# A change to a kernel

A Trainium2 kernel in Tile for eight cores. Each change is traced through the code before it is run; then its result is given, and at the end why.

## The inputs

From the reference program:

~~~python
kernel_name = 'mk_adaln_ffn_d1_seqx_r4_00b0e8'
~~~

The reference program's inputs, by name, type and shape, before any split over the cores:

~~~text
x: bfloat16 [32, 64, 1024]
cond_128: bfloat16 [32, 128]
fside_S_0: bfloat16 [64]
L0_cond_weight: bfloat16 [64, 16, 9]
L0_cond_c_weight: bfloat16 [64, 128]
L0_ffn_W: bfloat16 [1024, 1024]
L0_ffn_b: bfloat16 [1024]
L0_ffn_A: bfloat16 [4, 8, 1024]
L0_ffn_Bm: bfloat16 [4, 1024, 8]
L0_ffn_Wr: bfloat16 [4, 1024]
~~~

## The kernel

This version passes the check below.

~~~python
import numpy as np
import ml_dtypes
import concourse.bass as bass
from concourse import mybir
from concourse.libnrt import (
    PhysicalAddress,
    get_dma_mask_from_physical,
    logical_to_physical_core_id,
)
BF = mybir.dt.bfloat16
F32 = mybir.dt.float32
ACTF = mybir.ActivationFunctionType
ALU = mybir.AluOpType
AX = mybir.AxisListType
POOL = mybir.EngineType.Pool
SP = mybir.EngineType.SP
L = 1024
LB = 1032
GROUPS = [list(range(8))]
NARM = 256
CW = 256
def input_shard_spec():
    pair = ("core_a", "core_b")
    every = ("core_a", "core_b", "hbm")
    return {
        "x": (pair, None, None),
        "cond_128": (every, None),
        "L0_ffn_W": ("hbm", None),
        "L0_ffn_b": ("hbm",),
        "L0_ffn_Bm": (None, "hbm", None),
    }
def route(arm, rank):
    dst = logical_to_physical_core_id(
        arm.logical - arm.logical % 8 + rank, arm.node_id_4, trn_type="TRN2")
    pa = PhysicalAddress.from_phys(dst)
    return dict(pid=pa.pnc, routing_id=pa.rid,
                dma_engine_mask=get_dma_mask_from_physical(arm.pa.phys, dst))
def kernel(tc, ins, outs):
    with tc.manual_schedule():
        build(tc, ins, outs)
def build(tc, ins, outs):
    nc = tc.nc
    x, cond, side = ins["x"], ins["cond_128"], ins["fside_S_0"]
    cw, ccw = ins["L0_cond_weight"], ins["L0_cond_c_weight"]
    W, b, A, Bm, Wr = (ins["L0_ffn_" + k] for k in ("W", "b", "A", "Bm", "Wr"))
    out = outs[0]
    consts = np.eye(128, dtype=np.float32)
    ctab = nc.inline_tensor(consts.astype(ml_dtypes.bfloat16), name="ctab")
    with tc.tile_pool(name="sb", bufs=1) as sb, \
            tc.tile_pool(name="ps", bufs=1, space=bass.MemoryType.PSUM) as ps:
        cst = sb.tile([128, 128], BF, name="cst")
        wn = sb.tile([64, 144], BF, name="wn")
        xs = [sb.tile([128, 2, LB], BF, name=f"xs{t}") for t in range(2)]
        xr = [sb.tile([128, 2, 512], BF, name=f"xr{s}") for s in range(2)]
        sm = sb.tile([68, 128], BF, name="sm")
        srow = sb.tile([1, 64], BF, name="srow")
        ones = sb.tile([128, 128], BF, name="ones")
        ga_n = sb.tile([36, L], BF, name="ga_n")
        b_n = sb.tile([128, 4, 4, 8], BF, name="b_n")
        b_p = sb.tile([128, 4, 4, 8], BF, name="b_p")
        bt = sb.tile([128, 512], BF, name="bt")
        wnat = [sb.tile([128, L], BF, name=f"wnat{i}") for i in range(4)]
        WT = sb.tile([128, 8, 36 + 512], BF, name="WT")
        wz = sb.tile([128, 256], BF, name="wz")
        wd = sb.tile([64, 10, 16, 2], BF, name="wd")
        prp = [sb.tile([128, 128], BF, name=f"prp{i}") for i in range(4)]
        yT = [sb.tile([128, 8, 2, 2, 32], BF, name=f"yT{t}") for t in range(2)]
        yS = [sb.tile([128, 8, 128], BF, name=f"yS{t}") for t in range(2)]
        recv = [sb.tile([128, 8, CW], BF, name=f"rv{k}") for k in range(8)]
        nc.scalar.dma_start(out=wn[:], in_=cw.rearrange("o c k -> o (c k)"))
        nc.scalar.preload_act_table(ACTF.Exp)
        nc.gpsimd.dma_start(out=cst[:], in_=ctab[:, :])
        for t in range(2):
            flat = xs[t][:].rearrange("p n l -> p (n l)")
            for lo, hi in ((0, 4), (1027, LB + 4), (LB + 1027, 2 * LB)):
                nc.vector.memset(flat[:, lo:hi], 0.0)
        nc.vector.memset(wz[:], 0.0)
        nc.gpsimd.dma_start(out=sm[0:64, :], in_=ccw[:, :])
        nc.gpsimd.dma_start(out=sm[64:68, :], in_=cond[:, :])
        nc.vector.memset(ones[:], 1.0)
        nc.vector.memset(wd[:, 0, :, 0], 0.0)
        nc.vector.memset(wd[:, 9, :, 1], 0.0)
        nc.vector.memset(bt[:], 0.0)
        for i in range(4):
            nc.vector.memset(prp[i][:, 32:128], 0.0)
            nc.vector.memset(prp[i][:, 32:33], 1.0)
        def load_w(eng, i):
            eng.dma_start(out=wnat[i][:], in_=W[i * 128:(i + 1) * 128, :])
        def load_r(eng, h, s):
            g = h ^ s
            eng.dma_start(
                out=xr[s][:],
                in_=x[4 * g:4 * g + 4, :, h * 512:(h + 1) * 512]
                .rearrange("(t n) c l -> (n c) t l", t=2))
        def load_x(h, t, n):
            src = x[4 * h + 2 * t + n]
            nc.sync.dma_start(
                out=xs[t][:, n, 4:1027],
                in_=bass.AP(tensor=src.tensor, offset=src.offset,
                            ap=[[L, 64], [1, 2], [1, L - 1]]))
        for arm in tc.SwitchCoreId([SP], n=NARM):
            h = arm.logical % 2
            load_x(h, 0, 0)
            nc.sync.dma_start(out=srow[0:1, :], in_=side.rearrange("(a c) -> a c", a=1))
            nc.sync.dma_start(out=ga_n[32:36, :], in_=Wr[:, :])
            load_x(h, 0, 1)
            load_w(nc.sync, 0)
            load_w(nc.sync, 1)
            load_w(nc.sync, 2)
            load_w(nc.sync, 3)
            load_r(nc.sync, h, 0)
        nc.gpsimd.dma_start(out=ga_n[0:32, :], in_=A.rearrange("e r i -> (e r) i"))
        nc.gpsimd.dma_start(out=b_n[:], in_=Bm.rearrange("e (p j) r -> p e j r", j=4))
        with tc.collective(
            replica_groups=GROUPS, sems=14,
            shared_outs=[t_[:] for t_ in (*yS, *recv)],
        ) as cc:
            nc.gpsimd.dma_start(out=bt[32:33, :], in_=b.rearrange("(a c) -> a c", a=1))
            ident = cst[:, 0:128]
            def warm(n):
                misc = ps.tile([128, 256], F32, name="misc", tag="bank", bufs=8)
                for i in range(n):
                    nc.tensor.matmul(misc[:], wz[:, 0:128], wz[:], start=True, stop=True)
            warm(11)
            wv = wn[:].rearrange("o (c k) -> o k c", k=9)
            nc.vector.tensor_copy(wd[:, 1:10, :, 0], wv)
            nc.vector.tensor_copy(wd[:, 0:9, :, 1], wv)
            pw = [ps.tile([128, 5, 16], F32, name=f"pw{i}", tag="bank", bufs=8) for i in range(2)]
            for d in range(10):
                for q in range(4):
                    nc.tensor.matmul(
                        pw[d % 2][32 * q:32 * q + 32, d // 2, :],
                        wd[:, d].rearrange("o c s -> o (c s)"),
                        cst[0:64, 16 * q:16 * q + 16], start=True, stop=True)
            t2 = sb.tile([128, 6, 4, 16], BF, name="t2")
            def toeplitz(r):
                m0 = r // 2
                dst = t2[:, m0:m0 + 5, r, :]
                if r % 2 == 0:
                    nc.vector.tensor_copy(dst, pw[1][:])
                else:
                    nc.scalar.copy(dst, pw[0][:])
            smT = sb.tile([128, 68], BF, name="smT")
            beta = sb.tile([128, 4, 64], BF, name="beta")
            pb = ps.tile([128, 4, 64], F32, name="pb", tag="bank", bufs=8)
            def context():
                nc.tensor.matmul(
                    pb[:], ones[0:1, :], srow[:].unsqueeze(1).to_broadcast([1, 4, 64]),
                    start=True, stop=False, skip_group_check=True)
                pm = ps.tile([128, 68], BF, name="pm", tag="bank", bufs=8)
                nc.tensor.transpose(pm[:], sm[:], cst[0:68, 0:68])
                nc.vector.tensor_copy(smT[:], pm[:])
            def bias():
                for n in range(4):
                    nc.tensor.matmul(
                        pb[:, n, :], smT[:, 64 + n:65 + n].to_broadcast([128, 128]), smT[:, 0:64],
                        start=False, stop=True, skip_group_check=True)
                for t in range(2):
                    nc.vector.tensor_scalar_mul(
                        beta[:, 2 * t:2 * t + 2], pb[:, 2 * t:2 * t + 2], 1.0 / 32)
            prT = [sb.tile([128, 128], BF, name=f"prT{i}") for i in range(4)]
            def conv_half(t, hh):
                pc = [ps.tile([128, 4, 2, 16], F32, name=f"pc{q}", tag="bank", bufs=8)
                      for q in range(4)]
                rows = [slice(32 * q, 32 * q + 32) for q in range(4)]
                for n in range(2):
                    for m in (1, 2, 3, 4, 0, 5):
                        for q, row in enumerate(rows):
                            r0, r1 = (0, 2) if m == 0 else (2, 4) if m == 5 else (0, 4)
                            o = 512 * hh + 2 * m
                            nc.tensor.matmul(
                                pc[q][:, r0:r1, n, :], xs[t][row, n, o:o + 509:4],
                                t2[row, m, r0:r1, :],
                                start=(n == 0 and m == 1), stop=False, skip_group_check=True)
                for q, row in enumerate(rows):
                    nc.tensor.matmul(
                        pc[q][:], ones[row, :],
                        beta[row, 2 * t:2 * t + 2, 16 * q:16 * q + 16].unsqueeze(1)
                        .to_broadcast([32, 4, 2, 16]),
                        start=False, stop=True, skip_group_check=True)
                return pc
            def conv_evac(t, hh, pc):
                for q in range(4):
                    copy = nc.scalar.copy if q % 2 else nc.vector.tensor_copy
                    g = 16 * (q % 2)
                    copy(yT[t][:, 4 * hh:4 * hh + 4, :, q // 2, g:g + 16], pc[q][:])
            def pos(kt):
                o = 512 * (kt // 4) + kt % 4
                return slice(o, o + 509, 4)
            def wtrans(ot):
                halves = []
                for i in range(2):
                    pt = ps.tile([128, 4, 128], BF, name="ptw", tag="bank", bufs=8)
                    for kt in range(4):
                        nc.tensor.transpose(pt[:, kt, :], wnat[ot][:, pos(4 * i + kt)], ident)
                    halves.append(pt)
                return halves
            def wcopy(ot, i, pt, engine):
                dst = WT[:, 4 * i:4 * i + 4, 36 + 128 * ot:164 + 128 * ot]
                if engine is nc.scalar:
                    nc.scalar.copy(dst, pt[:])
                else:
                    nc.vector.tensor_copy(dst, pt[:])
            def router_weights():
                pg = ps.tile([128, 8, 36], BF, name="pga", tag="bank", bufs=8)
                for kt in range(8):
                    nc.tensor.transpose(pg[:, kt, :], ga_n[:, pos(kt)], cst[0:36, 0:36])
                nc.scalar.copy(WT[:, :, 0:36], pg[:])
            def lora_transpose():
                pbt = ps.tile([128, 128], BF, name="pbt", tag="bank", bufs=8)
                nc.tensor.transpose(pbt[:], b_p[:].rearrange("p j e r -> p (j e r)"), ident)
                return pbt
            def lora_copy(pbt):
                btv = bt[0:32, :].rearrange("k (p j) -> k j p", j=4)
                for j in range(4):
                    nc.scalar.activation(btv[:, j], pbt[32 * j:32 * j + 32, :], ACTF.Copy, scale=2.0)
            def ycol(tl, kt):
                t = tl // 2
                return yS[t][:, kt, :] if tl % 2 else yT[t][:, kt].rearrange("p n g c -> p (n g c)")
            def logits(tl):
                pg = ps.tile([128, 36], F32, name="pg", tag="bank", bufs=8)
                for kt in range(8):
                    nc.tensor.matmul(
                        pg[:], ycol(tl, kt), WT[:, kt, 0:36], start=(kt == 0), stop=(kt == 7))
                return pg
            def gates(tl, pg):
                nmx = sb.tile([128, 1], F32, name=f"nmx{tl}")
                nc.vector.tensor_reduce(
                    out=nmx[:], in_=pg[:, 32:36], axis=AX.X, op=ALU.max, negate=True)
                ex = sb.tile([128, 4], F32, name=f"ex{tl}")
                sme = sb.tile([128, 1], F32, name=f"sme{tl}")
                nc.scalar.activation(ex[:], pg[:, 32:36], ACTF.Exp, bias=nmx[:], accum_out=sme[:])
                return ex, sme
            def gates_rs(tl, pg, ex, sme):
                rs = sb.tile([128, 1], F32, name=f"rs{tl}")
                nc.vector.reciprocal(rs[:], sme[:])
                return tl, pg, ex, rs
            def gates_mul(tl, pg, ex, rs):
                nc.vector.scalar_tensor_tensor(
                    out=prp[tl][:, 0:32].rearrange("p (e r) -> p e r", e=4),
                    in0=pg[:, 0:32].rearrange("p (e r) -> p e r", e=4), scalar=rs[:],
                    in1=ex[:].unsqueeze(2).to_broadcast([128, 4, 8]), op0=ALU.mult, op1=ALU.mult)
            def gates_end(*g):
                gates_mul(*gates_rs(*g))
            def ptrans(tl, copy=nc.vector.tensor_copy):
                ppt = ps.tile([128, 128], BF, name="ppt", tag="bank", bufs=8)
                nc.tensor.transpose(ppt[:], prp[tl][:], ident)
                copy(prT[tl][:], ppt[:])
            acc = {}
            def base(k, between={}, split=False):
                tl, c = k % 4, k // 4
                po = ps.tile([128, CW], F32, name="po", tag="bank", bufs=8)
                w = CW // 2 if split else CW
                for i in range(8 * CW // w):
                    if i in between:
                        between[i]()
                    j, kt = i // 8 * w, i % 8
                    nc.tensor.matmul(
                        po[:, j:j + w], ycol(tl, kt),
                        WT[:, kt, 36 + c * CW + j:36 + c * CW + j + w],
                        start=(i == 0), stop=False, skip_group_check=True)
                acc[k] = po[:]
            def fin(k):
                tl, c = k % 4, k // 4
                po = acc.pop(k)
                sl = slice(c * CW, (c + 1) * CW)
                nc.tensor.matmul(po, prT[tl][:], bt[:, sl], start=False, stop=True,
                                 skip_group_check=True)
                nc.vector.tensor_tensor(
                    out=recv[k][:, 0, :], in0=po, in1=xr[tl % 2][:, tl // 2, sl], op=ALU.add)
            ov = out.rearrange("(p g t n) c l -> (n c) p g t l", g=2, t=2, n=2)
            def store(k, p0, p1):
                tl, c = k % 4, k // 4
                for h in range(2):
                    o = h * 512 + c * CW
                    nc.sync.dma_start(
                        out=ov[:, p0:p1, h ^ (tl % 2), tl // 2, o:o + CW],
                        in_=recv[k][:, 2 * p0 + h:2 * p1:2, :])
            late = {0: 10, 1: 11, 5: 12, 2: 13}
            def gather(arm, k):
                rank = arm.logical % 8
                if rank:
                    cc.remote_dma(
                        recv[k][:, rank, :], recv[k][:, 0, :],
                        remote_sem=cc.sems[late[k] if k in late and rank >= 4 else 2 + k],
                        **route(arm, 0))
                elif k in late:
                    cc.wait_inc(cc.sems[2 + k], 48, acquire=[recv[k][:, 1:4, :]])
                    store(k, 0, 2)
                    cc.wait_inc(cc.sems[late[k]], 32, acquire=[recv[k][:, 4:8, :]])
                    store(k, 2, 4)
                else:
                    cc.wait_inc(cc.sems[2 + k], 80, acquire=[recv[k][:, 1:8, :]])
                    store(k, 0, 4)
            def swap(arm, t):
                cc.remote_dma(
                    yS[t][:], yT[t][:].rearrange("p k n g c -> p k (n g c)"),
                    remote_sem=cc.sems[t], **route(arm, arm.logical % 8 ^ 1))
            def gathers(engines, ks, t=None, after=None):
                for arm in tc.SwitchCoreId(engines, n=NARM):
                    for k in ks:
                        gather(arm, k)
                        if k == after:
                            swap(arm, t)
                if t is not None:
                    cc.wait_inc(cc.sems[t], 16, acquire=[yS[t][:]])
            for r in (0, 2, 1, 3):
                toeplitz(r)
            context()
            warm(2)
            bias()
            warm(3)
            conv_evac(0, 0, conv_half(0, 0))
            router_weights()
            conv_evac(0, 1, conv_half(0, 1))
            nc.vector.memset(xs[1][:, :, 4:5], 0.0)
            for arm in tc.SwitchCoreId([SP], n=NARM):
                h = arm.logical % 2
                for n in range(2):
                    load_x(h, 1, n)
                load_r(nc.sync, h, 1)
            for arm in tc.SwitchCoreId([POOL], n=NARM):
                if arm.logical % 8 == 0:
                    cc.wait_entry_barrier(synchronizes=[])
                swap(arm, 0)
            cc.wait_inc(cc.sems[0], 16, acquire=[yS[0][:]])
            w0 = wtrans(0)
            nc.gpsimd.tensor_copy(b_p[:], b_n[:].rearrange("p e j r -> p j e r"))
            wcopy(0, 0, w0[0], nc.scalar)
            wcopy(0, 1, w0[1], nc.vector)
            w1 = wtrans(1)
            wcopy(1, 0, w1[0], nc.scalar)
            pg = logits(0)
            pbt = lora_transpose()
            wcopy(1, 1, w1[1], nc.vector)
            g = gates(0, pg)
            w2 = wtrans(2)
            wcopy(2, 0, w2[0], nc.scalar)
            lora_copy(pbt)
            gates_end(0, pg, *g)
            wcopy(2, 1, w2[1], nc.vector)
            base(0)
            ptrans(0)
            w3 = wtrans(3)
            wcopy(3, 0, w3[0], nc.vector)
            wcopy(3, 1, w3[1], nc.scalar)
            fin(0)
            g = {}
            def route_start(tl):
                pg = logits(tl)
                g[tl] = (tl, pg, *gates(tl, pg))
            base(4, {8: lambda: route_start(1)}, split=True)
            gates_end(*g[1])
            fin(4)
            h0 = conv_half(1, 0)
            ptrans(1, nc.scalar.copy)
            conv_evac(1, 0, h0)
            base(1)
            fin(1)
            conv_evac(1, 1, conv_half(1, 1))
            gathers([POOL, SP], [0, 4, 1], 1, 1)
            base(5, {5: lambda: route_start(2)})
            g2 = gates_rs(*g[2])
            fin(5)
            gates_mul(*g2)
            base(2, {6: lambda: ptrans(2, nc.scalar.copy)})
            base(6, {1: lambda: fin(2), 2: lambda: route_start(3)})
            gates_end(*g[3])
            fin(6)
            base(3, {6: lambda: ptrans(3, nc.scalar.copy)})
            fin(3)
            base(7)
            fin(7)
            gathers([POOL, SP], [5, 2, 6, 3, 7])
~~~

## The check

Each version is built for the chip and then run in the instruction-level simulator with its race detector on. The run must end, and the outputs must be finite and agree with the reference within bounds. A version can fail by a data race, a semaphore race, a deadlock, NaN or inf, wrong values, a read of memory that it has not written, or a refusal by the build. The simulator fills memory that was never written with NaN and refuses most reads of bytes that still belong to an earlier tile. Tile gives a tile its slot at its first write; tiles of one tag take their slots in the order in which the code first writes them, while other ready work may be reordered; a deadlock over slots is found when the kernel is built.

## Change 1, to the kernel above

~~~diff
--- before.py
+++ after.py
@@ -112,7 +112,7 @@
         nc.gpsimd.dma_start(out=ga_n[0:32, :], in_=A.rearrange("e r i -> (e r) i"))
         nc.gpsimd.dma_start(out=b_n[:], in_=Bm.rearrange("e (p j) r -> p e j r", j=4))
         with tc.collective(
-            replica_groups=GROUPS, sems=14,
+            replica_groups=GROUPS, sems=15,
             shared_outs=[t_[:] for t_ in (*yS, *recv)],
         ) as cc:
             nc.gpsimd.dma_start(out=bt[32:33, :], in_=b.rearrange("(a c) -> a c", a=1))
@@ -283,6 +283,7 @@
                     cc.remote_dma(
                         recv[k][:, rank, :], recv[k][:, 0, :],
                         remote_sem=cc.sems[late[k] if k in late and rank >= 4 else 2 + k],
+                        local_sem=cc.sems[14],
                         **route(arm, 0))
                 elif k in late:
                     cc.wait_inc(cc.sems[2 + k], 48, acquire=[recv[k][:, 1:4, :]])
@@ -295,13 +296,18 @@
             def swap(arm, t):
                 cc.remote_dma(
                     yS[t][:], yT[t][:].rearrange("p k n g c -> p k (n g c)"),
-                    remote_sem=cc.sems[t], **route(arm, arm.logical % 8 ^ 1))
+                    remote_sem=cc.sems[t], local_sem=cc.sems[14], **route(arm, arm.logical % 8 ^ 1))
             def gathers(engines, ks, t=None, after=None):
                 for arm in tc.SwitchCoreId(engines, n=NARM):
                     for k in ks:
                         gather(arm, k)
                         if k == after:
                             swap(arm, t)
+                    if t is None:
+                        if arm.logical % 8:
+                            cc.wait_inc(cc.sems[14], 160, block_collective=True)
+                        else:
+                            cc.wait_inc(cc.sems[14], 32, block_collective=True)
                 if t is not None:
                     cc.wait_inc(cc.sems[t], 16, acquire=[yS[t][:]])
             for r in (0, 2, 1, 3):
~~~

### Trace

1. The diff, hunk by hunk.
 - `sems=14` becomes `sems=15`, which adds index 14.
 - In `gather`, the non-zero ranks' remote DMA gains `local_sem=cc.sems[14]`.
 - In `swap`, the same operand is added for t = 0 and t = 1.
 - In `gathers`, a call with `t is None` ends each arm with a wait on `cc.sems[14]`: 160 for non-zero ranks, 32 for rank 0, with `block_collective=True`.
 - No tile, bank, tag, shape or pool changes.

2. Are the indices in range and free? `swap` uses 0 and 1. `2 + k` for k = 0..7 uses 2..9. `late` uses 10..13. Index 14 is the fifteenth semaphore, shared with none of these. `sems=15` closes it.

3. Which DMAs raise semaphore 14 on a non-zero rank? `swap(arm, 0)` runs once in the POOL switch. `gathers([POOL, SP], [0, 4, 1], 1, 1)` gives three gathers, and the swap for t = 1 after k = 1. `gathers([POOL, SP], [5, 2, 6, 3, 7])` gives five. That is eight gathers and two swaps, ten DMAs. At 16 each the sum is 160, the written constant. Rank 0 has only two swaps: 32.

4. Where does the wait stand? The first `gathers` call has t = 1, so `if t is None` skips it. The second call has the default, so the wait follows k = 7. All ten DMAs (on rank 0 the two swaps) are issued before it in each arm's code. No wait precedes its increments in program order; that suspicion closes.

5. Could a subset of increments meet the wait too early? If ten DMAs give 16 each, 160 is the full sum and none can be missing. The Trainium skill's DMA page warns of intermediate values on a semaphore shared by DMAs in flight; a wait for the whole sum avoids that case.

6. Does every gather give 16? The receiver's constants test this. For a k in `late`, ranks 1, 2, 3 signal `2 + k` and rank 0 waits for 48: 3 × 16. Ranks 4..7 signal `late[k]` and rank 0 waits for 32, with `acquire=[recv[k][:, 4:8, :]]`: four slices from four senders. Four at 16 would be 64; 32 is 8 each.
 For the other k, seven senders signal `2 + k` and the wait is 80. Seven at 16 would be 112; 3 × 16 + 4 × 8 = 80. Both constants agree: a gather from ranks 4..7 signals 8.

7. Why 8? `route` passes `dma_engine_mask=get_dma_mask_from_physical(arm.pa.phys, dst)`, which depends on the source and destination cores. The Trainium skill's overview page puts two dies on a chip, four cores each, which fits a split between ranks 0..3 and 4..7. The DMA page says each participating engine posts a +1 after its data. A mask of 8 engines then posts 8, matching step 6. The mask function's body is not printed; the constants supply its effect.

8. What do the swaps give? `cc.wait_inc(cc.sems[t], 16, ...)` passes on every rank with partner `rank ^ 1`. All four pairs lie inside one half, and each swap signals 16.

9. Sum semaphore 14 by rank, with the sender's completion posted by the same engines. Ranks 1..3: 8 × 16 + 2 × 16 = 160, met. Rank 0: 2 × 16 = 32, met. Ranks 4..7: 8 × 8 + 2 × 16 = 96, while the new branch `if arm.logical % 8:` demands 160. A shortfall of 64 remains and no other line raises `cc.sems[14]`. Those four cores would wait for ever.

10. Could the local increment be padded to 16? The DMA page describes a sequencer writing the remainder for an HWDGE copy, and SWDGE posting from all 16 engines. The remote constants of step 6 show no such padding under a mask on the receiver's side. How `local_sem` counts inside `remote_dma` is not printed, and the Trainium skill does not say; this is the remaining doubt.

11. Data effects. The new operands add no access to `recv`, `yS` or `yT`. The stores on rank 0 still follow their own waits. The meaning of `block_collective=True` is not printed; no acquire list accompanies it, and nothing after it in the kernel reads those tiles.

12. Weighing. Indices, rank 0 and ranks 1..3 close. The one fault is the uniform 160 on ranks 4..7, whose masked gathers supply 64 rather than 128. It holds on every schedule if local completions count as remote ones do. The forecast is a hang at the final wait on ranks 4..7, with some chance of a pass should the local count be padded.

Verdict before the run: it deadlocks (chance of passing: 24 in 100).

### Result

The version deadlocked.

~~~text
concourse.bass_interp.DeadlockException: Deadlock detected!
 Core 4 deadlocked waiting for Sem105 (collective_4_88), sem=0 is_ge 48 in instruction I-18695
 Core 4 deadlocked waiting for Sem97 (barrier_Pool_Activation_PE_DVE_SP_release), sem=0 is_ge 1 in instruction I-16206
~~~

## Trying a fix

Step 9 found it. Core 4, one of ranks 4..7, holds at `is_ge 48` with `sem=0`. Those four ranks need 96.

~~~diff
--- before.py
+++ after.py
@@ -306,5 +306,5 @@
                     if t is None:
                         if arm.logical % 8:
-                            cc.wait_inc(cc.sems[14], 160, block_collective=True)
+                            cc.wait_inc(cc.sems[14], 160 if arm.logical % 8 < 4 else 96, block_collective=True)
                         else:
                             cc.wait_inc(cc.sems[14], 32, block_collective=True)
~~~

Ranks 4..7 then wait for 8 × 8 + 2 × 16 = 96, ranks 1..3 for 160 and rank 0 for 32, each the full sum of its own DMAs. The arms now announce three totals on one slot, which is allowed. The remaining risk is a semaphore race that the hang hid, or a local count that differs from the remote one. Chance of passing: 77 in 100.

The patched version passed the check.

The pass confirms that 96 suffices on ranks 4..7, where 160 did not; it was not run on a chip. Tying Sem105 to `cc.sems[4]` was a guess, and the pass does not test it. The patch cures the fault: each rank still waits in Pool for all its own sends, so nothing of the change is given up.

## Why change 1 failed

A wait on a completion semaphore may ask for no more than this core's own sends add, and `dma_engine_mask` sets what each adds; rank 0's wait constants show that amount. Before the change no send had a `local_sem` and the kernel itself waited for none, so it wrote no sender's total. A chip should hang too (not run): the Trainium skill's DMA page has participating engines post a semaphore's increments. That this count carries over to the local semaphore of a masked remote DMA is inferred from rank 0's constants and the two runs.

The trace in hindsight. The forecast of the trace reached the right cause, and steps 6 and 9 decided it. Step 7 rested on the unprinted body of `get_dma_mask_from_physical`, and step 9 on the guess that local completions count like remote ones. The doubt of step 10, padding to 16, is settled as far as the totals go: 96 passes on ranks 4..7 and 160 does not. Step 12 named no second fault, and the patched version showed none.

To carry over. When a wait, blocking or only declared, is added on a completion semaphore shared by masked remote DMAs, sum the increments per rank from each route's engine count; the receiver's existing wait constants reveal that count.
